# Attention kernel: ACT/DVE hand-off of the Q and K projections in PSUM, plus placement of the group-norm statistics wait and of address arithmetic in the input loads

A Trainium2 kernel in raw Bass, reviewed for correctness before it was run.

## The reference

~~~python
import numpy as np
import jax
import jax.numpy as jnp
def _softmax(x, axis=-1):
    return jax.nn.softmax(x, axis=axis)
def _gelu(x):
    return jax.nn.gelu(x, approximate=True)
def _silu(x):
    return jax.nn.silu(x)
def _sigmoid(x):
    return jax.nn.sigmoid(x)
def _layernorm(x, axis=-1, eps=1e-5):
    m = jnp.mean(x, axis=axis, keepdims=True)
    v = jnp.var(x, axis=axis, keepdims=True)
    return (x - m) / jnp.sqrt(v + eps)
def _scatter_add(tgt, idx, src, axis=0):
    return tgt.at[idx].add(src)
def _segment_sum(src, seg, n):
    return jax.ops.segment_sum(src, seg, n)
kernel_name = 'mk_conv_preact_d1_conv_nchw768_fd60a1'
def setup_inputs(seed: int = 0):
    np.random.seed(seed)
    _w = jnp.asarray
    def _rec_inputs():
        import jax
        import jax.numpy as jnp
        _gk = jax.random.key(seed)
        x = -0.0001538 + 1 * jax.random.normal(jax.random.fold_in(_gk, 1), (8, 768, 32, 32), jnp.float32)
        return x
    x = _rec_inputs()
    def _L0_conv_setup():
        import jax, jax.numpy as jnp
        import numpy as np
        N_HEADS = 12
        D_EMBED = 768
        D_HEAD = D_EMBED // N_HEADS
        key = jax.random.key(seed)
        k1, k2, k3, k4, k5 = jax.random.split(key, 5)
        b, c, h, w = (8, D_EMBED, 32, 32)
        scale = 1.0 / np.sqrt(D_EMBED)
        return {'x': jax.random.normal(k1, (b, c, h, w), dtype=jnp.float32), 'in_proj_w': jax.random.normal(k2, (3 * D_EMBED, D_EMBED), dtype=jnp.float32) * scale, 'in_proj_b': jax.random.normal(k3, (3 * D_EMBED,), dtype=jnp.float32) * 0.02, 'out_proj_w': jax.random.normal(k4, (D_EMBED, D_EMBED), dtype=jnp.float32) * scale, 'out_proj_b': jax.random.normal(k5, (D_EMBED,), dtype=jnp.float32) * 0.02}
    _L0_conv_all = _L0_conv_setup()
    _L0_conv_in = {k: v for k, v in _L0_conv_all.items() if k in ('in_proj_w', 'in_proj_b', 'out_proj_w', 'out_proj_b', )}
    del _L0_conv_all
    return {
        "x": x,
        "L0_conv_in_proj_w": _L0_conv_in["in_proj_w"],
        "L0_conv_in_proj_b": _L0_conv_in["in_proj_b"],
        "L0_conv_out_proj_w": _L0_conv_in["out_proj_w"],
        "L0_conv_out_proj_b": _L0_conv_in["out_proj_b"],
    }
def reference(x, L0_conv_in_proj_w, L0_conv_in_proj_b, L0_conv_out_proj_w, L0_conv_out_proj_b):
    import jax
    import jax.numpy as jnp
    def _L0_conv_ref(x, in_proj_w, in_proj_b, out_proj_w, out_proj_b):
        import jax, jax.numpy as jnp
        import numpy as np
        N_HEADS = 12
        D_EMBED = 768
        D_HEAD = D_EMBED // N_HEADS
        b, c, h, w = x.shape
        s = h * w
        xs = x.reshape(b, c, s).transpose(0, 2, 1)
        qkv = xs @ in_proj_w.T + in_proj_b
        q, k, v = jnp.split(qkv, 3, axis=-1)
        q = q.reshape(b, s, N_HEADS, D_HEAD).transpose(0, 2, 1, 3)
        k = k.reshape(b, s, N_HEADS, D_HEAD).transpose(0, 2, 1, 3)
        v = v.reshape(b, s, N_HEADS, D_HEAD).transpose(0, 2, 1, 3)
        scores = jnp.einsum('bhqd,bhkd->bhqk', q, k) / jnp.sqrt(jnp.float32(D_HEAD))
        attn = jax.nn.softmax(scores, axis=-1)
        out = jnp.einsum('bhqk,bhkd->bhqd', attn, v)
        out = out.transpose(0, 2, 1, 3).reshape(b, s, c)
        out = out @ out_proj_w.T + out_proj_b
        return out.transpose(0, 2, 1).reshape(b, c, h, w)
    def _gn(v, G=32, eps=1e-5):
        B_, C_, H_, W_ = v.shape
        g = v.reshape(B_, G, C_ // G, H_, W_)
        m = jnp.mean(g, axis=(2, 3, 4), keepdims=True)
        s = jnp.var(g, axis=(2, 3, 4), keepdims=True)
        return ((g - m) / jnp.sqrt(s + eps)).reshape(v.shape)
    def _ln_c(v, eps=1e-6):
        m = jnp.mean(v, axis=1, keepdims=True)
        s = jnp.var(v, axis=1, keepdims=True)
        return (v - m) / jnp.sqrt(s + eps)
    def _ln_t(v, eps=1e-5):
        m = jnp.mean(v, axis=-1, keepdims=True)
        s = jnp.var(v, axis=-1, keepdims=True)
        return (v - m) / jnp.sqrt(s + eps)
    def _to_tokens(v):
        B_, C_, H_, W_ = v.shape
        return v.reshape(B_, C_, H_ * W_).transpose(0, 2, 1)
    def _from_tokens(t, like):
        B_, C_, H_, W_ = like.shape
        return t.transpose(0, 2, 1).reshape(B_, C_, H_, W_)
    x = x + _L0_conv_ref(_gn(x), L0_conv_in_proj_w, L0_conv_in_proj_b, L0_conv_out_proj_w, L0_conv_out_proj_b)
    return x
_drawn_inputs = setup_inputs
def setup_inputs(seed=0):
    import zlib
    import numpy as np
    out = dict(_drawn_inputs(seed))
    spreads = {}
    factors = {'L0_conv_in_proj_b': 2.841, 'L0_conv_out_proj_b': 2.783}
    for name, (base, spread) in spreads.items():
        noise = np.random.default_rng([zlib.crc32(name.encode()), seed]).standard_normal(out[name].shape)
        drawn = base * np.exp(spread * noise) if base else spread * noise
        out[name] = jnp.asarray(drawn.astype(out[name].dtype))
    for name, factor in factors.items():
        out[name] = (out[name] * factor).astype(out[name].dtype)
    return out
~~~

## The kernel before

This version failed with a data race:

~~~text
PsumBankConflict: PSUM bank conflict (core 0): DVE READ(ps_s) and the earlier Activation READ(ps_s) both use PSUM bank 0, partitions 64-95, and nothing orders them: the earlier instruction is Activation instruction #16 and engine DVE is only synchronized with Activation instructions through #15. Two engines may not access one 2048-byte PSUM bank within the same 32-partition quadrant at the same time, reads included and whether or not their bytes overlap (here partitions 64-127 on Activation and 64-127 on DVE): the bank is one single-ported RAM per partition and the hardware does not arbitrate. On trn2 the NEFF runs to completion and NRT reports TRAINIUM_NC_ERROR_TYPE_PSUM_COLLISION (NRT_EXEC_COMPLETED_WITH_ERR, code 1004), a colliding read can return corrupted data and a colliding Activation or DVE write is mostly dropped; measured for every pairing of a PE write, an Activation read or write and a DVE read or write in one block, clean across quadrants and across banks. Order the two with a semaphore wait, or put them on different banks. (neuron-cc's scheduler fences such pairs, in a pass concourse does not run; Tile serializes the accesses to each PSUM bank.)
Prior Instruction I-719 : ACT Activation out=[dt.float32r@qa_set+132096:[[2048, 64], [1, 1024]]] in=[dt.float32@ps_s_set+131072:[[2048, 64], [1, 1024]], dt.float32@bqkv_set+1152:[[18, 64], [1, 1]], 1, 0] func=ActivationFunctionType.Identity  update:S[q_dup]++1
[cut]
~~~

~~~python
from contextlib import ExitStack
import concourse.bass as bass
from concourse import mybir
F32 = mybir.dt.float32
F32R = mybir.dt.float32r
ALU = mybir.AluOpType
ACT = mybir.ActivationFunctionType
AX_X = mybir.AxisListType.X
P = 128
HALF = 512
D = 64
GROUPS = 32
GN_EPS = 1e-5
SCALE = 0.125
def conv_attention_kernel(nc, x, w_all, b_qkv, b_out, group_mean, out):
    B, C, S = x.shape
    CT = C // P
    PAIRS = C // P
    KT = S // P
    NH = S // HALF
    STEPS = 2 * KT
    LAG = 2
    PBUF = 4
    QKV = 3 * P
    WQ = CT * QKV
    WO = C
    MAX_TILES = [2, 1, 1, 1, 1, 1, 1, 0]
    assert S == NH * HALF and NH == 2 and sum(MAX_TILES) == KT and D * 2 == P
    w_hi_dram = nc.dram_tensor("w_hi_scratch", [PAIRS, P, WQ + WO], F32, kind="Internal").ap()
    w_lo_dram = nc.dram_tensor("w_lo_scratch", [PAIRS, P, WQ + WO], F32, kind="Internal").ap()
    x_dram = x.rearrange("b (p j) s -> b p j s", j=CT)
    out_dram = out.rearrange("b (p j) s -> b p j s", j=CT)
    with ExitStack() as ctx:
        def sb(name, shape, dt=F32):
            return ctx.enter_context(nc.sbuf_tensor(name, shape, dt))
        def sem(name):
            return ctx.enter_context(nc.semaphore(name))
        y = sb("y", [P, CT, S])
        xs = sb("xs", [P, 2, S])
        xh = sb("xh", [P, CT, S], F32R)
        xl = sb("xl", [P, CT, S], F32R)
        wqh = sb("wqh", [P, CT, QKV], F32R)
        wql = sb("wql", [P, CT, QKV], F32R)
        woh = sb("woh", [P, CT, P], F32R)
        wol = sb("wol", [P, CT, P], F32R)
        qa = sb("qa", [P, 2, S], F32R)
        ka = sb("ka", [P, 2, S], F32R)
        qb = sb("qb", [P, 2, S], F32R)
        kb = sb("kb", [P, 2, S], F32R)
        v = sb("v", [P, KT, 2, P], F32R)
        p_f = sb("p_f", [P, PBUF, S])
        p_h = sb("p_h", [P, 2, S], F32R)
        p_l = sb("p_l", [P, 2, S], F32R)
        psum_a = sb("psum_a", [P, S])
        psum_b = sb("psum_b", [P, S])
        o_bot = sb("o_bot", [P, HALF])
        o_sum = sb("o_sum", [P, HALF])
        o_rcp = sb("o_rcp", [P, HALF])
        o_n = sb("o_n", [P, S])
        oh = sb("oh", [P, S], F32R)
        ol = sb("ol", [P, S], F32R)
        mx = sb("mx", [P, 2, KT])
        ident = sb("ident", [P, P])
        ones = sb("ones", [P, D])
        bqkv = sb("bqkv", [P, PAIRS * 3])
        bout = sb("bout", [P, CT])
        gmean = sb("gmean", [P, P])
        st = sb("st", [P, CT * NH, 6])
        mv = sb("mv", [P, 2])
        gn = sb("gn", [P, 6])
        sums = [psum_a, psum_b]
        v_t = psum_b
        ps_s = ctx.enter_context(nc.psum_tensor("ps_s", [P, 2, S], F32))
        ps_m = ctx.enter_context(nc.psum_tensor("ps_m", [P, S], F32))
        ps_o = ctx.enter_context(nc.psum_tensor("ps_o", [P, S], F32))
        consts_in = sem("consts_in")
        w_raw_in = [sem(f"w_raw_in{i}") for i in range(2)]
        w_split_out = [sem(f"w_split_out{i}") for i in range(2)]
        wqkv_in = sem("wqkv_in")
        wout_in = sem("wout_in")
        y_in = sem("y_in")
        y_stored = sem("y_stored")
        xs_in = [sem(f"xs_in{i}") for i in range(2)]
        consts_set = sem("consts_set")
        w_hi_done = sem("w_hi_done")
        w_lo_done = sem("w_lo_done")
        stats_done = sem("stats_done")
        gn_step = sem("gn_step")
        gn_diff = sem("gn_diff")
        gn_mean = sem("gn_mean")
        gn_rstd = sem("gn_rstd")
        x_cent = sem("x_cent")
        x_hi = sem("x_hi")
        x_lo = sem("x_lo")
        q_proj = sem("q_proj")
        k_proj = sem("k_proj")
        v_proj = sem("v_proj")
        q_hi = sem("q_hi")
        q_lo = sem("q_lo")
        q_dup = sem("q_dup")
        k_hi = sem("k_hi")
        k_lo = sem("k_lo")
        k_dup = sem("k_dup")
        vt_done = sem("vt_done")
        v_turned = sem("v_turned")
        v_hi = sem("v_hi")
        v_lo = sem("v_lo")
        max_scores = [sem(f"max_scores{h}") for h in range(2)]
        max_taken = [sem(f"max_taken{h}") for h in range(2)]
        max_turned = [sem(f"max_turned{h}") for h in range(2)]
        max_row = [sem(f"max_row{h}") for h in range(2)]
        scores = sem("scores")
        p_done = sem("p_done")
        p_hi = sem("p_hi")
        p_lo = sem("p_lo")
        p_sum = sem("p_sum")
        pv = sem("pv")
        den = sem("den")
        rcp = sem("rcp")
        bot = sem("bot")
        o_added = sem("o_added")
        o_norm = sem("o_norm")
        o_hi = sem("o_hi")
        o_lo = sem("o_lo")
        y_proj = sem("y_proj")
        y_added = sem("y_added")
        block = ctx.enter_context(nc.Block())
        def loop(eng, body):
            with eng.Fori(0, B - 1) as b:
                with eng.Fori(0, PAIRS - 1) as pr:
                    body(b * PAIRS + pr, pr, b, False)
                body(b * PAIRS + PAIRS - 1, PAIRS - 1, b, True)
            with eng.Fori(0, PAIRS - 1) as pr:
                body((B - 1) * PAIRS + pr, pr, B - 1, False)
            body(B * PAIRS - 1, PAIRS - 1, B - 1, True)
        def has_next(b):
            return not (isinstance(b, int) and b == B - 1)
        @block.sync
        def _(sp):
            def load_slot(b, j, ring):
                sp.dma_start(xs[:, ring, :], x_dram[b, :, j, :]).then_inc(xs_in[ring], 16)
            sp.dma_start(bqkv[:], b_qkv).then_inc(consts_in, 16)
            sp.dma_start(bout[:], b_out).then_inc(consts_in, 16)
            sp.dma_start(gmean[:], group_mean).then_inc(consts_in, 16)
            raw = [y[:, 3 * i:3 * i + 3, :].rearrange("p j s -> p (j s)") for i in range(2)]
            hi = [xh[:, 3 * i:3 * i + 3, :].rearrange("p j s -> p (j s)").bitcast(F32) for i in range(2)]
            lo = [xl[:, 3 * i:3 * i + 3, :].rearrange("p j s -> p (j s)").bitcast(F32) for i in range(2)]
            for i in range(PAIRS + 1):
                if i < PAIRS:
                    if i >= 2:
                        sp.wait_ge(w_lo_done, i - 1)
                    sp.dma_start(raw[i % 2], w_all[i]).then_inc(w_raw_in[i % 2], 16)
                if i >= 1:
                    sp.wait_ge(w_hi_done, i)
                    sp.wait_ge(w_lo_done, i)
                    sp.dma_start(w_hi_dram[i - 1], hi[(i - 1) % 2]).then_inc(w_split_out[(i - 1) % 2], 16)
                    sp.dma_start(w_lo_dram[i - 1], lo[(i - 1) % 2]).then_inc(w_split_out[(i - 1) % 2], 16)
            for i in range(2):
                sp.wait_ge(w_split_out[i], 32 * (PAIRS // 2))
            def load_wqkv(pair):
                sp.dma_start(wqh[:].bitcast(F32), w_hi_dram[pair, :, 0:WQ].rearrange("p (j n) -> p j n", j=CT)).then_inc(wqkv_in, 16)
                sp.dma_start(wql[:].bitcast(F32), w_lo_dram[pair, :, 0:WQ].rearrange("p (j n) -> p j n", j=CT)).then_inc(wqkv_in, 16)
            def load_wout(pair):
                sp.dma_start(woh[:].bitcast(F32), w_hi_dram[pair, :, WQ:WQ + WO].rearrange("p (j n) -> p j n", j=CT)).then_inc(wout_in, 16)
                sp.dma_start(wol[:].bitcast(F32), w_lo_dram[pair, :, WQ:WQ + WO].rearrange("p (j n) -> p j n", j=CT)).then_inc(wout_in, 16)
            def normalise_loads(b):
                for j in range(CT):
                    if j >= 2:
                        sp.wait_ge(x_lo, b * CT + j - 1)
                    else:
                        sp.wait_ge(stats_done, b * CT + CT)
                    load_slot(b, j, j % 2)
            load_wqkv(0)
            load_wout(0)
            for j in range(CT):
                if j >= 1:
                    sp.wait_ge(stats_done, j)
                load_slot(0, j, 0)
            normalise_loads(0)
            def body(n, pair, b, last):
                if not last or has_next(b):
                    sp.wait_ge(v_proj, n + 1)
                    load_wqkv(0 if last else pair + 1)
                if has_next(b):
                    sp.wait_ge(x_lo, (b + 1) * CT)
                    sp.wait_ge(stats_done, n + CT)
                    load_slot(b + 1, pair, 0)
                if last and has_next(b):
                    normalise_loads(b + 1)
                if last:
                    sp.wait_ge(y_added, (n + 1) * CT)
                    sp.dma_start(out_dram[b], y[:]).then_inc(y_stored, 16)
                    if has_next(b):
                        sp.wait_ge(y_stored, (b + 1) * 16)
                        sp.dma_start(y[:], x_dram[b + 1]).then_inc(y_in, 16)
                if not last or has_next(b):
                    sp.wait_ge(y_proj, (n + 1) * CT)
                    load_wout(0 if last else pair + 1)
            sp.dma_start(y[:], x_dram[0]).then_inc(y_in, 16)
            loop(sp, body)
            sp.wait_ge(y_stored, 16 * B)
        @block.gpsimd
        def _(pool):
            nc.gpsimd.memset(ident[:], 0.0).then_inc(consts_set, 1)
            pool.wait_ge(consts_set, 1)
            nc.gpsimd.affine_select(out=ident[:], in_=ident[:], compare_op=ALU.not_equal, fill=1.0, base=0,
                                    pattern=[[-1, P]], channel_multiplier=1).then_inc(consts_set, 1)
            pool.wait_ge(consts_set, 2)
            nc.gpsimd.memset(ones[:], 1.0).then_inc(consts_set, 1)
            pool.wait_ge(consts_set, 3)
            nc.gpsimd.memset(gn[:, 5:6], -0.5).then_inc(consts_set, 1)
            pool.wait_ge(consts_set, 4)
            nc.gpsimd.memset(kb[D:D + 1, :, :].bitcast(F32), 1.0).then_inc(consts_set, 1)
            def rstd(b):
                pool.wait_ge(gn_step, b * 4 + 4)
                nc.gpsimd.tensor_tensor(gn[:, 4:5], gn[:, 3:4], gn[:, 5:6], ALU.pow).then_inc(gn_rstd, 1)
            pool.wait_ge(consts_set, 5)
            rstd(0)
            def body(n, pair, b, last):
                for h in range(2):
                    s = sums[h]
                    for t in range(1, KT):
                        g = h * KT + t
                        pool.wait_ge(p_done, n * STEPS + g + 1)
                        if t >= 2:
                            pool.wait_ge(p_sum, (n * 2 + h) * (KT - 1) + t - 1)
                        first = p_f[:, (g - 1) % PBUF, :] if t == 1 else s[:]
                        nc.gpsimd.tensor_tensor(s[:], first, p_f[:, g % PBUF, :], ALU.add).then_inc(p_sum, 1)
                        if h == 1 and t == 2 and last and has_next(b):
                            rstd(b + 1)
            loop(pool, body)
        @block.scalar
        def _(act):
            act.wait_ge(consts_in, 48)
            raw = [y[:, 3 * i:3 * i + 3, :] for i in range(2)]
            hi = [xh[:, 3 * i:3 * i + 3, :] for i in range(2)]
            for i in range(PAIRS):
                act.wait_ge(w_raw_in[i % 2], 16 * (i // 2 + 1))
                if i >= 2:
                    act.wait_ge(w_split_out[i % 2], 32 * (i // 2))
                nc.scalar.activation(hi[i % 2], raw[i % 2], ACT.Copy).then_inc(w_hi_done, 1)
            for i in range(2):
                act.wait_ge(w_split_out[i], 32 * (PAIRS // 2))
            def normalise_hi(b, j):
                act.wait_ge(x_cent, b * CT + j + 1)
                nc.scalar.activation(xh[:, j, :], xs[:, j % 2, :], ACT.Copy).then_inc(x_hi, 1)
            def evacuate_q(N, bias):
                act.wait_ge(q_proj, N + 1)
                for h in range(2):
                    rows = slice(D * h, D * h + D)
                    nc.scalar.activation(qa[0:D, h, :], ps_s[rows, 0, :], ACT.Identity, bias=bias[rows]).then_inc(q_hi, 1)
                    nc.scalar.activation(qa[D:P, h, :], ps_s[rows, 0, :], ACT.Identity, bias=bias[rows]).then_inc(q_dup, 1)
            def evacuate_k(N, bias):
                act.wait_ge(k_proj, N + 1)
                for h in range(2):
                    rows = slice(D * h, D * h + D)
                    nc.scalar.activation(ka[0:D, h, :], ps_s[rows, 1, :], ACT.Identity, bias=bias[rows]).then_inc(k_hi, 1)
                    nc.scalar.activation(kb[0:D, h, :], ps_s[rows, 1, :], ACT.Identity, bias=bias[rows]).then_inc(k_dup, 1)
            def max_to_row(count, h):
                act.wait_ge(max_turned[h], count + 1)
                nc.scalar.activation(qb[D:D + 1, h, :], ps_m[0:1, :], ACT.Copy, scale=-1.0).then_inc(max_row[h], 1)
            def evacuate_v(N, bias):
                act.wait_ge(v_proj, N + 1)
                nc.scalar.activation(v_t[:], ps_s[:, 0, :], ACT.Identity, bias=bias).then_inc(vt_done, 1)
            def v_high(N):
                act.wait_ge(v_turned, N + 1)
                nc.scalar.activation(v[:, :, :, 0:D], ps_s[:, 1, :].rearrange("p (t h d) -> p t h d", t=KT, h=2),
                                     ACT.Copy).then_inc(v_hi, 1)
            def move_bottom(n, h):
                act.wait_ge(pv, n * STEPS + h * KT + KT)
                for i in range(NH):
                    nc.scalar.activation(o_bot[D * i:D * i + D, :], ps_o[D:P, i * HALF:(i + 1) * HALF],
                                         ACT.Copy).then_inc(bot, 1)
            def bias_of(pair, which):
                c = pair * 3 + which
                return bqkv[:, c:c + 1] if isinstance(c, int) else bqkv[:, bass.ds(c, 1)]
            for j in range(CT):
                normalise_hi(0, j)
            evacuate_q(0, bias_of(0, 0))
            evacuate_k(0, bias_of(0, 1))
            evacuate_v(0, bias_of(0, 2))
            v_high(0)
            max_to_row(0, 0)
            def body(n, pair, b, last):
                norm = last and has_next(b)
                for g in range(STEPS):
                    act.wait_ge(scores, n * STEPS + g + 1)
                    if g >= PBUF:
                        act.wait_ge(p_lo, n * STEPS + g - PBUF + 1)
                        old = g - PBUF
                        adds = (old // KT) * (KT - 1) + max(old % KT, 1)
                        act.wait_ge(p_sum, n * 2 * (KT - 1) + adds)
                    nc.scalar.activation(p_f[:, g % PBUF, :], ps_s[:, g % 2, :], ACT.Exp, scale=SCALE).then_inc(p_done, 1)
                    if g >= 2:
                        act.wait_ge(pv, n * STEPS + g - 1)
                    nc.scalar.activation(p_h[:, g % 2, :], ps_s[:, g % 2, :], ACT.Exp, scale=SCALE).then_inc(p_hi, 1)
                    if g == KT - 2:
                        max_to_row(n, 1)
                    if g == KT + LAG - 1:
                        move_bottom(n, 0)
                    if norm and g >= KT + LAG + 1:
                        normalise_hi(b + 1, g - (KT + LAG + 1))
                nxt = (not last) or has_next(b)
                if norm:
                    for j in range(STEPS - (KT + LAG + 1), CT):
                        normalise_hi(b + 1, j)
                pair_next = 0 if last else pair + 1
                if nxt:
                    evacuate_q(n + 1, bias_of(pair_next, 0))
                move_bottom(n, 1)
                if nxt:
                    evacuate_k(n + 1, bias_of(pair_next, 1))
                act.wait_ge(o_norm, n * 4 + 4)
                nc.scalar.activation(oh[:], o_n[:], ACT.Copy).then_inc(o_hi, 1)
                if nxt:
                    evacuate_v(n + 1, bias_of(pair_next, 2))
                    v_high(n + 1)
                    max_to_row(n + 1, 0)
            loop(act, body)
        @block.vector
        def _(dve):
            raw = [y[:, 3 * i:3 * i + 3, :] for i in range(2)]
            hi = [xh[:, 3 * i:3 * i + 3, :].bitcast(F32) for i in range(2)]
            lo = [xl[:, 3 * i:3 * i + 3, :] for i in range(2)]
            for i in range(PAIRS):
                dve.wait_ge(w_hi_done, i + 1)
                if i >= 2:
                    dve.wait_ge(w_split_out[i % 2], 32 * (i // 2))
                nc.vector.tensor_tensor(lo[i % 2], raw[i % 2], hi[i % 2], ALU.subtract).then_inc(w_lo_done, 1)
            for i in range(2):
                dve.wait_ge(w_split_out[i], 32 * (PAIRS // 2))
            def slot_stats(b, j):
                dve.wait_ge(xs_in[0], (b * (CT + CT // 2) + j + 1) * 16)
                for i in range(NH):
                    c = j * NH + i
                    dst = st[:, c, :] if isinstance(c, int) else st[:, bass.ds(c, 1), :]
                    last = nc.vector.bn_stats(dst, xs[:, 0, i * HALF:(i + 1) * HALF])
                last.then_inc(stats_done, 1)
            def gn_first(b):
                dve.wait_ge(stats_done, b * CT + CT)
                nc.vector.bn_aggr(mv[:], st[:]).then_inc(gn_step, 1)
            def gn_second(b):
                dve.wait_ge(gn_mean, b * 2 + 1)
                nc.vector.tensor_copy(gn[:, 0:1], ps_m[:, 0:1]).then_inc(gn_step, 1)
                dve.wait_ge(gn_step, b * 4 + 2)
                nc.vector.tensor_tensor(gn[:, 1:2], mv[:, 0:1], gn[:, 0:1], ALU.subtract).then_inc(gn_diff, 1)
                dve.wait_ge(gn_diff, b + 1)
                nc.vector.scalar_tensor_tensor(gn[:, 2:3], gn[:, 1:2], gn[:, 1:2], mv[:, 1:2],
                                               ALU.mult, ALU.add).then_inc(gn_step, 1)
            def gn_third(b):
                dve.wait_ge(gn_mean, b * 2 + 2)
                nc.vector.tensor_scalar(gn[:, 3:4], ps_m[:, 0:1], GN_EPS, None, ALU.add).then_inc(gn_step, 1)
            def normalise(b, j):
                if isinstance(j, int) and j == 0:
                    dve.wait_ge(gn_rstd, b + 1)
                r = j % 2
                before = b * (CT + CT // 2) + CT if r == 0 else b * (CT // 2)
                dve.wait_ge(xs_in[r], (before + j // 2 + 1) * 16)
                nc.vector.tensor_scalar(xs[:, r, :], xs[:, r, :], gn[:, 0:1], gn[:, 4:5],
                                        ALU.subtract, ALU.mult).then_inc(x_cent, 1)
                dve.wait_ge(x_hi, b * CT + j + 1)
                nc.vector.tensor_tensor(xl[:, j, :], xs[:, r, :], xh[:, j, :].bitcast(F32), ALU.subtract).then_inc(x_lo, 1)
            def q_low(N, bias):
                dve.wait_ge(q_hi, 2 * (N + 1))
                for h in range(2):
                    rows = slice(D * h, D * h + D)
                    nc.vector.scalar_tensor_tensor(qb[0:D, h, :], ps_s[rows, 0, :], bias[rows], qa[0:D, h, :].bitcast(F32),
                                                   ALU.add, ALU.subtract).then_inc(q_lo, 1)
            def k_low(N, bias):
                dve.wait_ge(k_hi, 2 * (N + 1))
                for h in range(2):
                    rows = slice(D * h, D * h + D)
                    nc.vector.scalar_tensor_tensor(ka[D:P, h, :], ps_s[rows, 1, :], bias[rows], ka[0:D, h, :].bitcast(F32),
                                                   ALU.add, ALU.subtract).then_inc(k_lo, 1)
            def v_low(N):
                dve.wait_ge(v_hi, N + 1)
                nc.vector.tensor_tensor(v[:, :, :, D:P], ps_s[:, 1, :].rearrange("p (t h d) -> p t h d", t=KT, h=2),
                                        v[:, :, :, 0:D].bitcast(F32), ALU.subtract).then_inc(v_lo, 1)
            def take_max(count, h, t):
                dve.wait_ge(max_scores[h], count * KT + t + 1)
                nc.vector.tensor_reduce(mx[:, h, t:t + 1], ps_m[:], AX_X, ALU.max).then_inc(max_taken[h], 1)
            def reciprocal(n, h):
                dve.wait_ge(den, n * 2 + h + 1)
                nc.vector.reciprocal(o_rcp[:], ps_m[:, 0:HALF]).then_inc(rcp, 1)
            def add_bottom(n, h):
                dve.wait_ge(bot, (n * 2 + h) * 2 + 2)
                for i in range(NH):
                    nc.vector.tensor_tensor(o_sum[D * i:D * i + D, :], ps_o[0:D, i * HALF:(i + 1) * HALF],
                                            o_bot[D * i:D * i + D, :], ALU.add).then_inc(o_added, 1)
            def normalise_out(n, h):
                dve.wait_ge(rcp, n * 2 + h + 1)
                dve.wait_ge(o_added, (n * 2 + h) * 2 + 2)
                for i in range(NH):
                    nc.vector.tensor_tensor(o_n[D * h:D * h + D, i * HALF:(i + 1) * HALF], o_sum[D * i:D * i + D, :],
                                            o_rcp[D * i:D * i + D, :], ALU.mult).then_inc(o_norm, 1)
            def add_y(n, j, with_bias):
                dve.wait_ge(y_proj, n * CT + j + 1)
                if with_bias:
                    nc.vector.scalar_tensor_tensor(y[:, j, :], ps_s[:, j % 2, :], bout[:, j:j + 1], y[:, j, :],
                                                   ALU.add, ALU.add).then_inc(y_added, 1)
                else:
                    nc.vector.tensor_tensor(y[:, j, :], ps_s[:, j % 2, :], y[:, j, :], ALU.add).then_inc(y_added, 1)
            def bias_of(pair, which):
                c = pair * 3 + which
                return bqkv[:, c:c + 1] if isinstance(c, int) else bqkv[:, bass.ds(c, 1)]
            for j in range(CT):
                slot_stats(0, j)
            gn_first(0)
            gn_second(0)
            gn_third(0)
            for j in range(CT):
                normalise(0, j)
            q_low(0, bias_of(0, 0))
            k_low(0, bias_of(0, 1))
            for t in range(KT):
                take_max(0, 0, t)
                if t == 2:
                    v_low(0)
            def body(n, pair, b, last):
                norm = last and has_next(b)
                taken = 0
                for g in range(STEPS):
                    if g < KT:
                        for _ in range(MAX_TILES[g]):
                            take_max(n, 1, taken)
                            taken += 1
                    dve.wait_ge(p_hi, n * STEPS + g + 1)
                    if g >= 2:
                        dve.wait_ge(pv, n * STEPS + g - 1)
                    nc.vector.tensor_tensor(p_l[:, g % 2, :], p_f[:, g % PBUF, :], p_h[:, g % 2, :].bitcast(F32),
                                            ALU.subtract).then_inc(p_lo, 1)
                    if g == 3 and has_next(b):
                        slot_stats(b + 1, pair)
                    if norm:
                        if g == 4:
                            gn_first(b + 1)
                        if g == KT:
                            gn_second(b + 1)
                        if g == KT + 1:
                            gn_third(b + 1)
                    if g == KT + LAG - 1:
                        add_bottom(n, 0)
                    if g == KT + LAG:
                        reciprocal(n, 0)
                        normalise_out(n, 0)
                    if norm and g >= KT + LAG + 1:
                        normalise(b + 1, g - (KT + LAG + 1))
                nxt = (not last) or has_next(b)
                pair_next = 0 if last else pair + 1
                if norm:
                    for j in range(STEPS - (KT + LAG + 1), CT):
                        normalise(b + 1, j)
                if nxt:
                    q_low(n + 1, bias_of(pair_next, 0))
                add_bottom(n, 1)
                if nxt:
                    k_low(n + 1, bias_of(pair_next, 1))
                reciprocal(n, 1)
                normalise_out(n, 1)
                dve.wait_ge(o_hi, n + 1)
                nc.vector.tensor_tensor(ol[:], o_n[:], oh[:].bitcast(F32), ALU.subtract).then_inc(o_lo, 1)
                if nxt:
                    take_max(n + 1, 0, 0)
                    take_max(n + 1, 0, 1)
                    v_low(n + 1)
                for j in range(CT):
                    if nxt:
                        take_max(n + 1, 0, j + 2)
                    if j == 0:
                        dve.wait_ge(y_in, b * 16 + 16)
                    add_y(n, j, last)
            loop(dve, body)
        @block.tensor
        def _(pe):
            pe.wait_ge(consts_set, 5)
            pe.wait_ge(consts_in, 48)
            def average(b, k):
                pe.wait_ge(gn_step, b * 4 + 2 * k + 1)
                col = mv[:, 0:1] if k == 0 else gn[:, 2:3]
                nc.tensor.matmul(ps_m[:, 0:1], gmean[:], col, start=True, stop=True).then_inc(gn_mean, 1)
            def project(N, which, buf, done, b, wait_x):
                w = slice(which * P, which * P + P)
                for j in range(CT):
                    if wait_x:
                        pe.wait_ge(x_lo, b * CT + j + 1)
                    for k, (ws, xx) in enumerate(((wqh, xh), (wqh, xl), (wql, xh))):
                        for i in range(NH):
                            last = nc.tensor.matmul(ps_s[:, buf, i * HALF:(i + 1) * HALF], ws[:, j, w],
                                                    xx[:, j, i * HALF:(i + 1) * HALF],
                                                    start=(j == 0 and k == 0), stop=(j == CT - 1 and k == 2))
                last.then_inc(done, 1)
            def max_scores_tile(count, h, t):
                for i in range(NH):
                    last = nc.tensor.matmul(ps_m[:, i * HALF:(i + 1) * HALF], qa[:, h, t * P:(t + 1) * P],
                                            ka[:, h, i * HALF:(i + 1) * HALF], start=True, stop=True)
                last.then_inc(max_scores[h], 1)
            def turn_max(count, h):
                pe.wait_ge(max_taken[h], (count + 1) * KT)
                for t in range(KT):
                    last = nc.tensor.transpose(ps_m[0:1, t * P:(t + 1) * P], mx[:, h, t:t + 1], ident[:])
                last.then_inc(max_turned[h], 1)
            def turn_v(N):
                pe.wait_ge(vt_done, N + 1)
                for t in range(KT):
                    last = nc.tensor.transpose(ps_s[:, 1, t * P:(t + 1) * P], v_t[:, t * P:(t + 1) * P], ident[:])
                last.then_inc(v_turned, 1)
            def denominator(n, h):
                pe.wait_ge(p_sum, (n * 2 + h + 1) * (KT - 1))
                for i in range(NH):
                    last = nc.tensor.matmul(ps_m[D * i:D * i + D, 0:HALF], ones[:],
                                            sums[h][:, i * HALF:(i + 1) * HALF], start=True, stop=True)
                last.then_inc(den, 1)
            def score_step(n, g):
                h, t = g // KT, g % KT
                if g >= 2:
                    pe.wait_ge(p_hi, n * STEPS + g - 1)
                if t == 0:
                    pe.wait_ge(max_row[h], n + 1)
                keys = slice(t * P, (t + 1) * P)
                for kk, qq, rows in ((ka, qa, P), (kb, qb, D + 1)):
                    for i in range(NH):
                        last = nc.tensor.matmul(ps_s[:, g % 2, i * HALF:(i + 1) * HALF], kk[0:rows, h, keys],
                                                qq[0:rows, h, i * HALF:(i + 1) * HALF],
                                                start=(rows == P), stop=(rows != P))
                last.then_inc(scores, 1)
            def value_step(n, g):
                h, t = g // KT, g % KT
                if g == KT:
                    pe.wait_ge(o_added, n * 4 + 2)
                pe.wait_ge(p_hi, n * STEPS + g + 1)
                for k, pp in enumerate((p_h, p_l)):
                    if k == 1:
                        pe.wait_ge(p_lo, n * STEPS + g + 1)
                    for i in range(NH):
                        last = nc.tensor.matmul(ps_o[:, i * HALF:(i + 1) * HALF], v[:, t, h, :],
                                                pp[:, g % 2, i * HALF:(i + 1) * HALF],
                                                start=(t == 0 and k == 0), stop=(t == KT - 1 and k == 1))
                last.then_inc(pv, 1)
            def wait_q_k(N):
                pe.wait_ge(q_dup, 2 * (N + 1))
                pe.wait_ge(q_lo, 2 * (N + 1))
                pe.wait_ge(k_dup, 2 * (N + 1))
                pe.wait_ge(k_lo, 2 * (N + 1))
            average(0, 0)
            average(0, 1)
            pe.wait_ge(wqkv_in, 32)
            project(0, 0, 0, q_proj, 0, True)
            project(0, 1, 1, k_proj, 0, False)
            pe.wait_ge(q_dup, 2)
            pe.wait_ge(q_lo, 2)
            project(0, 2, 0, v_proj, 0, False)
            wait_q_k(0)
            for t in range(KT):
                if t >= 1:
                    pe.wait_ge(max_taken[0], t)
                max_scores_tile(0, 0, t)
                if t == 1:
                    turn_v(0)
            turn_max(0, 0)
            def body(n, pair, b, last):
                norm = last and has_next(b)
                nxt = (not last) or has_next(b)
                pe.wait_ge(v_lo, n + 1)
                tile = 0
                for g in range(STEPS):
                    score_step(n, g)
                    if g < KT:
                        for _ in range(MAX_TILES[g]):
                            if tile >= 1:
                                pe.wait_ge(max_taken[1], n * KT + tile)
                            max_scores_tile(n, 1, tile)
                            tile += 1
                    if g == KT - 1:
                        turn_max(n, 1)
                    if norm and g == KT + 1:
                        average(b + 1, 0)
                    if norm and g == KT + 2:
                        average(b + 1, 1)
                    if g >= LAG:
                        value_step(n, g - LAG)
                    if g == KT + LAG:
                        if norm:
                            pe.wait_ge(gn_step, (b + 1) * 4 + 4)
                        denominator(n, 0)
                value_step(n, STEPS - 2)
                if nxt:
                    pe.wait_ge(p_hi, n * STEPS + STEPS - 1)
                    pe.wait_ge(wqkv_in, 32 * (n + 2))
                    project(n + 1, 0, 0, q_proj, b + 1, norm)
                value_step(n, STEPS - 1)
                if nxt:
                    project(n + 1, 1, 1, k_proj, b, False)
                pe.wait_ge(rcp, n * 2 + 1)
                denominator(n, 1)
                if nxt:
                    pe.wait_ge(q_dup, 2 * (n + 2))
                    pe.wait_ge(q_lo, 2 * (n + 2))
                    project(n + 1, 2, 0, v_proj, b, False)
                    wait_q_k(n + 1)
                    pe.wait_ge(rcp, n * 2 + 2)
                    max_scores_tile(n + 1, 0, 0)
                    pe.wait_ge(max_taken[0], (n + 1) * KT + 1)
                    max_scores_tile(n + 1, 0, 1)
                    turn_v(n + 1)
                pe.wait_ge(wout_in, 32 * (n + 1))
                pe.wait_ge(o_lo, n + 1)
                for j in range(CT):
                    if nxt:
                        pe.wait_ge(max_taken[0], (n + 1) * KT + j + 2)
                        max_scores_tile(n + 1, 0, j + 2)
                    if j == 1 and nxt:
                        pe.wait_ge(v_lo, n + 2)
                    if j >= 2:
                        pe.wait_ge(y_added, n * CT + j - 1)
                    for k, (ws, oo) in enumerate(((woh, oh), (woh, ol), (wol, oh))):
                        for i in range(NH):
                            mm = nc.tensor.matmul(ps_s[:, j % 2, i * HALF:(i + 1) * HALF], ws[:, j, :],
                                                  oo[:, i * HALF:(i + 1) * HALF], start=(k == 0), stop=(k == 2))
                    mm.then_inc(y_proj, 1)
                if nxt:
                    turn_max(n + 1, 0)
                pe.wait_ge(y_added, n * CT + CT)
            loop(pe, body)
def kernel(x, L0_conv_in_proj_w, L0_conv_in_proj_b, L0_conv_out_proj_w, L0_conv_out_proj_b):
    import numpy as np
    import concourse.bacc as bacc
    from concourse.bass_utils import run_bass_kernel_spmd
    x = np.asarray(x)
    B, C, H, W = x.shape
    S, CT, PAIRS = H * W, C // P, C // P
    w_in = np.asarray(L0_conv_in_proj_w).reshape(3, PAIRS, P, P, CT)
    w_in = w_in.transpose(1, 3, 4, 0, 2).reshape(PAIRS, P, CT * 3 * P)
    w_out = np.asarray(L0_conv_out_proj_w).reshape(P, CT, PAIRS, P)
    w_out = w_out.transpose(2, 3, 1, 0).reshape(PAIRS, P, CT * P)
    arrays = {
        "x_dram": np.ascontiguousarray(x.reshape(B, C, S)),
        "w_all_dram": np.ascontiguousarray(np.concatenate([w_in, w_out], axis=2)),
        "b_qkv_dram": np.ascontiguousarray(np.asarray(L0_conv_in_proj_b).reshape(3, PAIRS, P).transpose(2, 1, 0).reshape(P, PAIRS * 3)),
        "b_out_dram": np.ascontiguousarray(np.asarray(L0_conv_out_proj_b).reshape(P, CT)),
        "group_mean_dram": np.kron(np.eye(GROUPS), np.full((P // GROUPS, P // GROUPS), GROUPS / P)).astype(np.float32),
    }
    nc = bacc.Bacc("TRN2", target_bir_lowering=False, num_devices=1)
    args = [nc.dram_tensor(n, a.shape, mybir.dt.from_np(a.dtype), kind="ExternalInput").ap() for n, a in arrays.items()]
    out = nc.dram_tensor("out_dram", (B, C, S), F32, kind="ExternalOutput").ap()
    conv_attention_kernel(nc, *args, out)
    r = run_bass_kernel_spmd(nc, [arrays], core_ids=[0])
    return r.results[0]["out_dram"].reshape(B, C, H, W)
~~~

## The change

The change orders the DVE low-half computation of Q and K behind ACT's last read of the same rows of `ps_s`. It uses the existing `q_dup` and `k_dup` counts head by head and drops `q_hi` and `k_hi`. It also moves the DVE wait on `stats_done` ahead of the probability split at step 4. On the sync engine, `load_slot` computes DMA addresses and wait values before it blocks, so each load can issue as soon as its buffer is free.

~~~diff
--- before.py
+++ after.py
@@ -94,12 +94,10 @@
         x_lo = sem("x_lo")
         q_proj = sem("q_proj")
         k_proj = sem("k_proj")
         v_proj = sem("v_proj")
-        q_hi = sem("q_hi")
         q_lo = sem("q_lo")
         q_dup = sem("q_dup")
-        k_hi = sem("k_hi")
         k_lo = sem("k_lo")
         k_dup = sem("k_dup")
         vt_done = sem("vt_done")
         v_turned = sem("v_turned")
@@ -136,10 +134,15 @@
         def has_next(b):
             return not (isinstance(b, int) and b == B - 1)
         @block.sync
         def _(sp):
-            def load_slot(b, j, ring):
-                sp.dma_start(xs[:, ring, :], x_dram[b, :, j, :]).then_inc(xs_in[ring], 16)
+            def load_slot(b, j, ring, waits=()):
+                src = x_dram[b, :, j, :]
+                if not isinstance(b, int):
+                    sp.lower_val(src.offset * 4)
+                for s, value in [(s, value if isinstance(value, int) else (sp.lower_val(value), value)[1]) for s, value in waits]:
+                    sp.wait_ge(s, value)
+                sp.dma_start(xs[:, ring, :], src).then_inc(xs_in[ring], 16)
             sp.dma_start(bqkv[:], b_qkv).then_inc(consts_in, 16)
             sp.dma_start(bout[:], b_out).then_inc(consts_in, 16)
             sp.dma_start(gmean[:], group_mean).then_inc(consts_in, 16)
             raw = [y[:, 3 * i:3 * i + 3, :].rearrange("p j s -> p (j s)") for i in range(2)]
@@ -164,13 +167,10 @@
                 sp.dma_start(woh[:].bitcast(F32), w_hi_dram[pair, :, WQ:WQ + WO].rearrange("p (j n) -> p j n", j=CT)).then_inc(wout_in, 16)
                 sp.dma_start(wol[:].bitcast(F32), w_lo_dram[pair, :, WQ:WQ + WO].rearrange("p (j n) -> p j n", j=CT)).then_inc(wout_in, 16)
             def normalise_loads(b):
                 for j in range(CT):
-                    if j >= 2:
-                        sp.wait_ge(x_lo, b * CT + j - 1)
-                    else:
-                        sp.wait_ge(stats_done, b * CT + CT)
-                    load_slot(b, j, j % 2)
+                    free = (x_lo, b * CT + j - 1) if j >= 2 else (stats_done, b * CT + CT)
+                    load_slot(b, j, j % 2, [free])
             load_wqkv(0)
             load_wout(0)
             for j in range(CT):
                 if j >= 1:
@@ -181,11 +181,9 @@
                 if not last or has_next(b):
                     sp.wait_ge(v_proj, n + 1)
                     load_wqkv(0 if last else pair + 1)
                 if has_next(b):
-                    sp.wait_ge(x_lo, (b + 1) * CT)
-                    sp.wait_ge(stats_done, n + CT)
-                    load_slot(b + 1, pair, 0)
+                    load_slot(b + 1, pair, 0, [(x_lo, (b + 1) * CT), (stats_done, n + CT)])
                 if last and has_next(b):
                     normalise_loads(b + 1)
                 if last:
                     sp.wait_ge(y_added, (n + 1) * CT)
@@ -247,15 +245,15 @@
             def evacuate_q(N, bias):
                 act.wait_ge(q_proj, N + 1)
                 for h in range(2):
                     rows = slice(D * h, D * h + D)
-                    nc.scalar.activation(qa[0:D, h, :], ps_s[rows, 0, :], ACT.Identity, bias=bias[rows]).then_inc(q_hi, 1)
+                    nc.scalar.activation(qa[0:D, h, :], ps_s[rows, 0, :], ACT.Identity, bias=bias[rows])
                     nc.scalar.activation(qa[D:P, h, :], ps_s[rows, 0, :], ACT.Identity, bias=bias[rows]).then_inc(q_dup, 1)
             def evacuate_k(N, bias):
                 act.wait_ge(k_proj, N + 1)
                 for h in range(2):
                     rows = slice(D * h, D * h + D)
-                    nc.scalar.activation(ka[0:D, h, :], ps_s[rows, 1, :], ACT.Identity, bias=bias[rows]).then_inc(k_hi, 1)
+                    nc.scalar.activation(ka[0:D, h, :], ps_s[rows, 1, :], ACT.Identity, bias=bias[rows])
                     nc.scalar.activation(kb[0:D, h, :], ps_s[rows, 1, :], ACT.Identity, bias=bias[rows]).then_inc(k_dup, 1)
             def max_to_row(count, h):
                 act.wait_ge(max_turned[h], count + 1)
                 nc.scalar.activation(qb[D:D + 1, h, :], ps_m[0:1, :], ACT.Copy, scale=-1.0).then_inc(max_row[h], 1)
@@ -335,10 +333,9 @@
                     c = j * NH + i
                     dst = st[:, c, :] if isinstance(c, int) else st[:, bass.ds(c, 1), :]
                     last = nc.vector.bn_stats(dst, xs[:, 0, i * HALF:(i + 1) * HALF])
                 last.then_inc(stats_done, 1)
-            def gn_first(b):
-                dve.wait_ge(stats_done, b * CT + CT)
+            def gn_first():
                 nc.vector.bn_aggr(mv[:], st[:]).then_inc(gn_step, 1)
             def gn_second(b):
                 dve.wait_ge(gn_mean, b * 2 + 1)
                 nc.vector.tensor_copy(gn[:, 0:1], ps_m[:, 0:1]).then_inc(gn_step, 1)
@@ -360,16 +357,16 @@
                                         ALU.subtract, ALU.mult).then_inc(x_cent, 1)
                 dve.wait_ge(x_hi, b * CT + j + 1)
                 nc.vector.tensor_tensor(xl[:, j, :], xs[:, r, :], xh[:, j, :].bitcast(F32), ALU.subtract).then_inc(x_lo, 1)
             def q_low(N, bias):
-                dve.wait_ge(q_hi, 2 * (N + 1))
                 for h in range(2):
+                    dve.wait_ge(q_dup, 2 * N + h + 1)
                     rows = slice(D * h, D * h + D)
                     nc.vector.scalar_tensor_tensor(qb[0:D, h, :], ps_s[rows, 0, :], bias[rows], qa[0:D, h, :].bitcast(F32),
                                                    ALU.add, ALU.subtract).then_inc(q_lo, 1)
             def k_low(N, bias):
-                dve.wait_ge(k_hi, 2 * (N + 1))
                 for h in range(2):
+                    dve.wait_ge(k_dup, 2 * N + h + 1)
                     rows = slice(D * h, D * h + D)
                     nc.vector.scalar_tensor_tensor(ka[D:P, h, :], ps_s[rows, 1, :], bias[rows], ka[0:D, h, :].bitcast(F32),
                                                    ALU.add, ALU.subtract).then_inc(k_lo, 1)
             def v_low(N):
@@ -404,9 +401,10 @@
                 c = pair * 3 + which
                 return bqkv[:, c:c + 1] if isinstance(c, int) else bqkv[:, bass.ds(c, 1)]
             for j in range(CT):
                 slot_stats(0, j)
-            gn_first(0)
+            dve.wait_ge(stats_done, CT)
+            gn_first()
             gn_second(0)
             gn_third(0)
             for j in range(CT):
                 normalise(0, j)
@@ -423,8 +421,10 @@
                     if g < KT:
                         for _ in range(MAX_TILES[g]):
                             take_max(n, 1, taken)
                             taken += 1
+                    if norm and g == 4:
+                        dve.wait_ge(stats_done, (b + 2) * CT)
                     dve.wait_ge(p_hi, n * STEPS + g + 1)
                     if g >= 2:
                         dve.wait_ge(pv, n * STEPS + g - 1)
                     nc.vector.tensor_tensor(p_l[:, g % 2, :], p_f[:, g % PBUF, :], p_h[:, g % 2, :].bitcast(F32),
@@ -432,9 +432,9 @@
                     if g == 3 and has_next(b):
                         slot_stats(b + 1, pair)
                     if norm:
                         if g == 4:
-                            gn_first(b + 1)
+                            gn_first()
                         if g == KT:
                             gn_second(b + 1)
                         if g == KT + 1:
                             gn_third(b + 1)
~~~

## The check

The check is the build for the chip, then a run in the instruction-level simulator with its race detector on. The run must end, and the outputs must be finite and agree with the reference within bounds. The ways it can end:

A. it passes
B. a data race: two accesses to the same memory (SBUF, PSUM or DRAM) that nothing orders, a PSUM bank conflict among them
C. a semaphore race: a wait that different increments can meet, or an increment or clear that is not ordered with a wait and can change what the wait sees
D. deadlock or hang: instructions wait on each other for ever, whether the build finds the cycle, the simulator stops, or the run times out
E. NaN or inf turns up in an output or on the way
F. wrong values: finite, but they differ from the reference by more than the check allows
G. a read of memory that was never written or still holds another tile's data, or an access out of bounds
H. the build refuses the kernel: no space, an operand or instruction that the hardware rules do not allow, or a check of the builder such as low-precision accumulation
I. the chip stops the program with an error

## The review, before the run

Constants: B=8, CT=PAIRS=6, KT=8, STEPS=16. `ps_s` buffers 0 and 1 hold banks 0-1 and 2-3, `ps_m` holds banks 4-5, and `ps_o` holds banks 6-7.

**Q/K evacuation (the reported conflict).** ACT reads `ps_s[rows, 0, :]` twice per head, and only the second read increments `q_dup`. DVE now waits `q_dup >= 2*N + h + 1`.
- For h=0 both reads of partitions 0-63 are complete. ACT may still be reading partitions 64-127, which are other quadrants. The Trainium skill's PSUM page says different quadrants of one bank do not collide.
- For h=1 the wait is 2N+2, so all four ACT reads are done. This covers Activation #16, which the old wait missed.
- `qa[0:D, h, :]` comes from the earlier ACT instruction, so in-order completion covers it without its own increment.
- `k_low` follows the same pattern on banks 2-3. No waiter on `q_hi` or `k_hi` remains.

**Later PSUM hand-offs, never reached by the failing run.**
- Buffer 0: V projection waits `q_dup` and `q_lo`; `turn_v` waits `vt_done`; the output projection follows. Safe.
- Buffer 1: `turn_v` follows `wait_q_k`; `v_low` follows `v_hi`; output tile j=1 waits `v_lo, n + 2`. Safe.
- Score buffers: step g waits `p_hi` of step g-2. Q projection waits `n*STEPS + STEPS - 1`; K projection follows `value_step(15)`, which waits for all 16. Safe.
- `ps_m`: `turn_max` waits eight `max_taken`; step 8 waits `max_row[1]` before `average` or `denominator`. `denominator(n, 0)` waits `gn_step` (b+1)*4+4 when statistics ran; `denominator(n, 1)` waits `rcp` 2n+1; the next maxima wait 2n+2. Safe.
- `ps_o`: DVE waits both `bot` increments, and value step 8 waits `o_added` 4n+2. The next pair's step 0 follows `y_added`, which DVE issues after `add_bottom(n, 1)`. Safe.

**`stats_done`.** Batch b+1 finishes at (b+2)*6, exactly the moved wait. The last `slot_stats` is at g=3 and the wait is at g=4, so DVE cannot wait on its own future. `bn_aggr` still comes after the wait. The prologue waits CT.

**Input loads.** Wait values are unchanged: `n + CT` equals (b+1)*6 + pair. `xs_in[0]` gains nine loads per batch and `xs_in[1]` three, matching `CT + CT // 2` and `CT // 2`. Ring 1 is free because an earlier load in that batch's sequence waited on all of the previous `x_lo`.

**SBUF reuse.** `p_f` waits `p_lo` and the `p_sum` count; for g<4 the previous `o_norm` wait implies both. `p_h` and `p_l` wait on `pv`. `psum_b`, shared as `v_t`, is rewritten only after `v_proj`, which PE issues after `denominator(n, 1)`. `o_n`, `oh`, `o_bot` and `y` are each ordered through `o_hi`, scores, `o_added`/`o_norm` and `y_proj`.

**Deadlock.** In the last pair of a batch, DVE at g=8 waits for `average` at PE g=9, which needs only `p_hi` of step 7 and `gn_step` from g=4. `gn_third` at g=9 needs PE g=10, before value step 8. `max_to_row(n, 1)` after ACT step 6 needs PE step 7, which needs only `p_hi` of step 5. No cycle found.

**Numerics and initial contents.** The hi/lo products, the row of ones in `kb` and the weight layouts are unchanged and consistent. Every element read is written first.

**Build.** `q_low` for h=1 mixes a bias at partition 64 with `qa` at partition 0. The Trainium skill's VectorE page describes a compiler refusal for such operands. The previous version carried the same instruction past the build, so it is not new.

**Least trusted place:** `sp.lower_val(src.offset * 4)` and the lowering of wait values. They depend on builder behaviour not visible here. The DMA and waits still use the original expressions, so a duplicate register should be harmless.

A 0.81, B 0.06, C 0.02, D 0.03, E 0.01, F 0.03, G 0.01, H 0.03, I 0.00

Forecast: A

## The result

The version passed the check.

## Why

**The Q hand-off.** The earlier failure decides this one. Its message names an ACT read of `ps_s` from partition 64 that writes `qa` from partition 64 at offset 1024 in the row and ends with `update:S[q_dup]++1`. That is `qa[D:P, h, :]` for h=1.

The count agrees. ACT issues six weight copies and six `normalise_hi` copies, then four reads in `evacuate_q`. Counted from 1, those four are #13 to #16, and the last increment of `q_hi` belongs to #15. The message says DVE was "only synchronized with Activation instructions through #15". The old `dve.wait_ge(q_hi, 2 * (N + 1))` therefore released DVE one ACT read too soon.

The new line is `dve.wait_ge(q_dup, 2 * N + h + 1)`.
- At N=0 and h=0 it needs 1, so #14 has completed and both reads of partitions 0-63 are over. ACT may still read partitions 64-127. The message itself calls such pairs "clean across quadrants".
- At h=1 it needs 2, so #16 has completed.

A threshold of `2 * N + 1` for both heads would have left h=1 racing with ACT. Moving the increment from the second read to the first would have restored the old fault. Neither was run.

**The K hand-off.** `k_low` waits `k_dup` in the same form, against ACT's reads of `ps_s[rows, 1, :]`. The old `k_hi` wait had the same gap, but the earlier run stopped at Q. Repairing Q alone was not run; by the code it would have met the same conflict at K.

**The increments that were dropped.** `qa[0:D, h, :]` and `ka[0:D, h, :]` are now written by ACT instructions that increment nothing. DVE and PE read them after waiting on the following ACT instruction. The detector accepted this, in line with its wording "synchronized with Activation instructions through".

**The moved statistics wait.** Batch b+1 finishes its statistics at (b+2)·6, which is the value in `dve.wait_ge(stats_done, (b + 2) * CT)`. DVE issues the sixth `slot_stats` at g=3 and waits at g=4, so it waits on work it has already issued. `bn_aggr` follows at the same step, after one subtraction. Placing the wait at g=3 ahead of `slot_stats` would have made DVE wait for an increment it had yet to issue. This was not run.

**The loads.** The thresholds passed into `load_slot` are the old ones: `(b + 1) * CT` on `x_lo`, `n + CT` on `stats_done`, and in `normalise_loads` `b * CT + j - 1` on `x_lo` or `b * CT + CT` on `stats_done`. Every wait still precedes its `dma_start`. `xs_in[0]` gains nine loads a batch and `xs_in[1]` three, as `CT + CT // 2` and `CT // 2` require.

**Places behind the old stop.** The earlier run says nothing about them; this pass does.
- `ps_m` passes from `turn_max` through `max_row[1]`, `average`, `gn_step` and `rcp`.
- `ps_s` buffer 1 passes from the K projection through `turn_v`, `v_low` and the output projection.
- `ps_o` is held by `bot` and `o_added`.

**Not settled.** The runs do not show what instructions `sp.lower_val` emits, or whether it saves time. Nor do they separate the effects of the three groups of edits.

## On a chip

The Trainium skill's VectorE page says the compiler back end refuses a `scalar_tensor_tensor` whose SBUF inputs, pointer scalar included, start at different partitions. For h=1, `q_low` and `k_low` pair `bias[rows]` at partition 64 with `qa` or `ka` at partition 0; this check's build accepted that, and whether every route to the chip does is not run. The accuracy of the float32r products and of `Exp` on silicon, and the timing, are also open, because no run printed here measures them.

## The review in hindsight

The forecast was right. The deciding step was the head-by-head count: `q_dup` at 2N+1 closes both ACT reads of partitions 0-63, and 2N+2 "covers Activation #16, which the old wait missed". Following `ps_s`, `ps_m` and `ps_o` past the old stopping point also mattered, since a first-fault report does not vouch for later code.

One step in the deadlock paragraph was too short. It says PE step 7 "needs only `p_hi` of step 5", but `turn_max(n, 1)` at that step also waits `max_taken[1]` for all eight tiles. The conclusion survives: `MAX_TILES` puts the eighth `take_max` at DVE step 6, before DVE waits `p_hi` of step 6, so DVE can reach it while ACT waits in `max_to_row(n, 1)`.

The doubt about `lower_val` was narrowed by noting that the wait and the DMA keep their original expressions, which is as far as the printed code allows.

## What to carry to other kernels

When one engine reads the same 32-partition quadrants of a PSUM bank several times and another engine reads them next, what orders the two must cover the last of those reads, not only the one that produced the data. Reads against reads in one bank and 32-partition quadrant were reported as a conflict here. Work out the threshold for each loop index, and apply the same repair to every twin path, because a run stops at the first conflict. When a wait is moved earlier on an engine whose own instructions raise the semaphore, check that the last increment is already issued at the new place.
